# A change to a kernel

A Trainium2 kernel in raw Bass. Each change is traced through the code before it is run; then its result is given, and at the end why.

## The inputs

From the reference program:

~~~python
kernel_name = 'mk_decoder_preln_d2_seqx_r8_70d83c'
~~~

The reference program's inputs, by name, type and shape:

~~~text
x: float32 [8, 56, 128]
ctx_768: float32 [8, 1500, 96]
L0_attn_qkv_w: float32 [384, 128]
L0_attn_qkv_b: float32 [384]
L0_attn_kn_g: float32 [8]
L0_attn_kn_b: float32 [8]
L0_attn_vn_g: float32 [8]
L0_attn_vn_b: float32 [8]
L0_attn_temperature: float32 [16, 1, 1]
L0_attn_attn_bias: float32 [16, 8, 8]
L0_attn_p1_w: float32 [128, 128]
L0_attn_p1_b: float32 [128]
L0_attn_p2_w: float32 [128, 128]
L0_attn_p2_b: float32 [128]
L0_xattn_Wq: float32 [128, 128]
L0_xattn_bq: float32 [128]
L0_xattn_Wk: float32 [96, 128]
L0_xattn_bk: float32 [128]
L0_xattn_Wv: float32 [96, 128]
L0_xattn_bv: float32 [128]
L0_xattn_Wo: float32 [128, 128]
L0_xattn_bo: float32 [128]
L0_ffn_w_gate: float32 [384, 128]
L0_ffn_w_up: float32 [384, 128]
L0_ffn_w_down: float32 [128, 384]
L1_attn_Wp: float32 [128, 256]
L1_attn_bp: float32 [256]
L1_attn_g1: float32 [4, 256]
L1_attn_Whg: float32 [4, 256, 768]
L1_attn_bhg: float32 [4, 768]
L1_attn_Wo: float32 [4, 384, 256]
L1_attn_bo: float32 [4, 256]
L1_attn_g2: float32 [4, 256]
L1_attn_gf: float32 [256]
L1_attn_Wf: float32 [256, 128]
L1_attn_bf: float32 [128]
L1_xattn_g_x: float32 [128]
L1_xattn_b_x: float32 [128]
L1_xattn_g_c: float32 [96]
L1_xattn_b_c: float32 [96]
L1_xattn_Wq: float32 [128, 1024]
L1_xattn_Wk: float32 [96, 1024]
L1_xattn_Wv: float32 [96, 1024]
L1_xattn_Wo: float32 [1024, 128]
L1_ffn_w_gate: float32 [512, 128]
L1_ffn_w_up: float32 [512, 128]
L1_ffn_w_down: float32 [128, 512]
~~~

## The kernel

This version passes the check below. Parts that the changes do not touch are left out, as marked.

~~~python
import math
from contextlib import ExitStack
import concourse.bass as bass
from concourse import mybir
F32 = mybir.dt.float32
F32R = mybir.dt.float32r
BF16 = mybir.dt.bfloat16
I32 = mybir.dt.int32
ALU = mybir.AluOpType
ACT = mybir.ActivationFunctionType
AX = mybir.AxisListType
B, Q, C = 8, 56, 128
N = B * Q
TOK = 112
TT = N // TOK
S, CC = 1500, 96
KT, KP = 12, 125
CA = CC + 1
H = 16
HQ = H * Q
HALF = HQ // 2
NR = HQ // 128
D0, D1 = 8, 64
CLAMP = 10000.0
EPS = 1e-5
MAGIC = 1.5 * 2.0 ** 23
HID, DI = 256, 384
L = 4
I0, I1 = 384, 512
SB = 3
PB = 5
LAG = 3
HALVES = 2 * KT
CB = 3
EDGE = 1.25 * 2.0 ** -11
EDGE_AT = 504
TOP = 40.0
TOP_EXP = math.exp(TOP)
LN2 = 0.6931471805599453
EXP_LN_SET = "natural_log_exp_and_others"
VECTORS = [("L0_attn_qkv_b", 3), ("L0_attn_p1_b", 1), ("L0_attn_p2_b", 1), ("L0_xattn_bq", 1), ("L0_xattn_bo", 1),
# ... lines 42 to 44 left out
ROW_OF = {name: sum(k for _, k in VECTORS[:n]) for n, (name, _) in enumerate(VECTORS)}
ROWS = sum(k for _, k in VECTORS)
FINISH = {4: "den", 5: "spread"}
CENTRE, SQUARE, SQUARES, ROOT, SCALE = 22, 23, 0, 1, 3
SPLIT_Q = 4
def slots(turns, rows, shift):
    return {**{i: ("turn", r) for r, i in enumerate(turns)}, **{i: ("rows", r) for r, i in enumerate(rows)}, shift: ("shift", 0)}
PREP = [slots((5, 7, 8), (9, 11, 13, 15, 17, 18, 19), 21), slots((5, 7, 8), (9, 11, 13, 15, 16, 17, 19), 21)]
def decoder_kernel(nc, p, out):
    with ExitStack() as ctx:
        def sb(name, shape, dt=F32):
            return ctx.enter_context(nc.sbuf_tensor(name, shape, dt))
        made = {}
        def on(name):
            if name not in made:
                made[name] = ctx.enter_context(nc.semaphore(name))
            return made[name]
        ps = ctx.enter_context(nc.psum_tensor("ps", [128, 8 * 512], F32))
        def bank(n, cols=512, at=0):
            return ps[:, 512 * n + at:512 * n + at + cols]
# ... lines 65 to 77 left out
        HN = sb("HN", [128, 2, N])
        xtok = HN[0:TOK, :, :].rearrange("p k n -> p (k n)")[:, 0:TT * C].rearrange("p (t c) -> p t c", t=TT)
        X = sb("X", [128, N])
        Y = sb("Y", [128, N])
        Ypad = sb("Ypad", [128, B, 64])
        SQ = sb("SQ", [128, 2, N])
        RS = sb("RS", [128, N])
        LG = sb("LG", [128, N])
# ... lines 86 to 88 left out
        PM = sb("PM", [128, 3, N])
        PN = sb("PN", [128, 3, N])
        PO = sb("PO", [128, 3, N])
        PQ = sb("PQ", [128, 3, N])
        HH = sb("HH", [128, 2, N])
        vrows = sb("vrows", [ROWS, 128])
        vcols = sb("vcols", [128, ROWS])
        def vec(name, k=0, n=1):
            return vcols[:, ROW_OF[name] + k:ROW_OF[name] + k + n]
# ... lines 98 to 109 left out
        KV = PO[:, :, :].rearrange("p m n -> p (m n)")[:, 0:1024].rearrange("p (t c) -> p t c", t=4)
        KV2 = PN[:, :, :].rearrange("p m n -> p (m n)")[:, 0:1024].rearrange("p (t c) -> p t c", t=4)
        KVM = PM[:, :, :].rearrange("p m n -> p (m n)")[:, 0:1024].rearrange("p (b c) -> p b c", b=B)
# ... lines 113 to 117 left out
        KG = [sb("KG", [128, H, CA])] * 2
        VO = [sb("VO", [CA, H, 128])] * 2
# ... lines 120 to 124 left out
        CRAW = [raw[0:KP, i * KT * CC:(i + 1) * KT * CC].rearrange("p (t c) -> p t c", t=KT) for i in range(CB)]
        DG = sb("DG", [CC, CA])
        turned = sb("turned", [128, 8 * 128 + 8 * CA])
        VM = turned[:, 0:H * CA].rearrange("p (h c) -> p h c", h=H)
# ... lines 129 to 132 left out
        QT = wide_room[0:CA, :].rearrange("p (b n) -> p b n", b=B)
        whg = wide_room[:, 0:L * 4 * DI].rearrange("p (l k n) -> p l k n", l=L, k=2)
        QH = [sb(f"QH{i}", [CA, HQ], F32R) for i in range(2)]
        QL = [sb(f"QL{i}", [CA, HQ], F32R) for i in range(2)]
        CTH = [sb(f"CTH{i}", [CA, S], F32R) for i in range(2)]
        CTL = [sb(f"CTL{i}", [CA, S], F32R) for i in range(2)]
        q_size = SQ[0:CA, :, :].rearrange("p k n -> p (k n)").bitcast(BF16)[:, 0:HQ]
        c_size = sb("c_size", [CA, 1], BF16)
        shifted = SQ[0:CA, :, :].rearrange("p k n -> p (k n)")
        CX = [sb(f"CX{i}", [KP, KT, CA]) for i in range(2)]
        CSQ = PO[0:KP, :, :].rearrange("p m n -> p (m n)")[:, 0:KT * CC].rearrange("p (t c) -> p t c", t=KT)
        cst = sb("cst", [KP, 4, KT])
        PW = HALF + 1
        prob_room = sb("prob_room", [128, PB * PW + 2 * HQ])
        P = prob_room[0:KP, 0:PB * PW].rearrange("p (i n) -> p i n", i=PB)
        LB = [prob_room[0:KP, PB * PW + i * HQ:PB * PW + (i + 1) * HQ] for i in range(2)]
        wo = prob_room[:, 0:L * 3 * HID].rearrange("p (l k n) -> p l k n", l=L, k=3)
        MX = [sb(f"MX{i}", [128, NR]) for i in range(2)]
        DN = sb("DN", [128, NR])
        UB = UBroom[0:CA, :]
# ... lines 153 to 165 left out
        NH = N // 2
        half_of = [slice(NH * s, NH * s + NH) for s in range(2)]
        FG, ZG, ST, RL = [[t[:, :, :].rearrange("p m n -> p (m n)")[:, 3 * NH * s:3 * NH * (s + 1)].rearrange("p (m n) -> p m n", m=3)
# ... lines 169 to 172 left out
        def room(t, at, shape):
            n = shape[0] * shape[1]
            return t[0:TOK, :, :].rearrange("p m n -> p (m n)")[:, at:at + n].rearrange("p (a c) -> p a c", a=shape[0])
# ... lines 176 to 186 left out
        def load_ctx(sp, b):
            if b >= 2:
                sp.wait_ge(on("p_used"), HALVES * (b - 1))
            src = p["ctx_768"][b].rearrange("(t p) c -> p t c", p=KP)
            sp.dma_start(CX[b % 2][:, :, 0:CC], src).then_inc(on("ctx_loaded%d" % (b % 2)), 16)
# ... lines 192 to 238 left out
            def link(ins):
                step[0] += 1
                ins.then_inc(on("pool_step"), 1)
                pool.wait_ge(on("pool_step"), step[0])
            def diagonal(t, value):
                pool.memset(t, 0.0).then_inc(on("pool_step"), 1)
                step[0] += 1
                pool.wait_ge(on("pool_step"), step[0])
                link(pool.affine_select(out=t, in_=t, compare_op=ALU.not_equal, fill=value, base=0,
                                        pattern=[[-1, 128]], channel_multiplier=1))
# ... lines 249 to 275 left out
        def _(pe):
            pe.wait_ge(on("const_ready"), 1)
            mm = pe.matmul
            def flip(dst, src, idn=ident):
                k = src.shape[0]
                return pe.transpose(dst, src, idn[0:k, 0:k])
# ... lines 282 to 301 left out
            def norm(n, src):
                pe.wait_ge(on("ln_in"), n + 1)
                mm(bank(0, N), center[:, :], src, start=True, stop=True).then_inc(on("ln_centred"), 1)
                pe.wait_ge(on("ln_squared"), n + 1)
                mm(bank(1, N), mean128[:, :], SQ[:, 0, :], start=True, stop=True).then_inc(on("ln_var"), 1)
# ... lines 307 to 328 left out
            def heads_q(l, src):
                for h in range(H):
                    if h >= 4:
                        pe.wait_ge(on("qt_copied%d" % (h % 2)), (l * H + h - 4) // 2 + 1)
                    mm(bank(h % 4, N)[0:CA, :], KG[l][:, h, :], src, start=True, stop=True).then_inc(on("qt_made"), 1)
            def prep(l, b, step, first=False):
                g = l * B + b
                what, r = step
                if what == "turn":
                    if r == 0 and l == 0:
                        pe.wait_ge(on("ctx_loaded%d" % (b % 2)), 16 * (b // 2 + 1))
                    if r == 0 and l == 1:
                        pe.wait_ge(on("c_normal"), b + 1)
                    if b >= 1:
                        if g >= 2 and r == 0:
                            pe.wait_ge(on("den_inverse"), g - 1)
                        elif g >= 2:
                            pe.wait_ge(on("u_normal"), g - 1)
                    elif r == 0:
                        pe.wait_ge(on("qt_copied0"), (l + 1) * H // 2)
                        pe.wait_ge(on("qt_copied1"), (l + 1) * H // 2)
                    for j in range(4):
                        last = flip(bank((r + 2) % 3, KP, KP * j)[0:CA, :], CX[g % 2][:, 4 * r + j, :])
                    last.then_inc(on("ct_made"), 1)
                if what == "rows":
                    pe.wait_ge(on("ct_split"), 3 * (g + 1))
                    pe.wait_ge(on("q_split"), g + 1)
                    ahead = 2 if first else 1
                    if r >= ahead:
                        pe.wait_ge(on("max_ready"), NR * g + r - ahead + 1)
                    at = 3 * (r % 2) if first else 0
                    if r == NR - 1:
                        pe.wait_ge(on("q_size"), g + 1)
                        pe.wait_ge(on("c_size"), g + 1)
                        for n in range(NR):
                            mm(bank(2, 1, EDGE_AT + n), q_size[:, 128 * n:128 * n + 128], c_size[:, 0:1], start=True, stop=True)
                    for j in range(3):
                        last = mm(bank(at + j, 500), QH[g % 2][:, 128 * r:128 * r + 128], CTH[g % 2][:, 500 * j:500 * j + 500], start=True, stop=True)
                    last.then_inc(on("rows_made"), 1)
                if what == "shift":
                    pe.wait_ge(on("max_final"), g + 1)
                    for r in range(NR):
                        last = mm(ps[0:KP, 128 * r:128 * r + 128], MX[g % 2][:, r:r + 1].to_broadcast([128, KP]), negident[:, :], start=True, stop=True)
                    last.then_inc(on("shift_made"), 1)
            def scores(l, b, i):
                g = (l * B + b) * HALVES + i
                kt, half = i // 2, i % 2
                k = (l * B + b) % 2
                if i == 0:
                    pe.wait_ge(on("qs_ready"), l * B + b + 1)
                if g >= SB:
                    pe.wait_ge(on("p_made"), g - SB + 1)
                ch, cl = (t[k][:, KP * kt:KP * kt + KP] for t in (CTH, CTL))
                qh, ql = (t[k][:, HALF * half:HALF * half + HALF] for t in (QH, QL))
                dst = bank(3 + g % SB, HALF)[0:KP, :]
                mm(dst, ch, qh, start=True, stop=False)
                mm(dst, ch, ql, start=False, stop=False)
                mm(dst, cl, qh, start=False, stop=True).then_inc(on("s_made"), 1)
            def values(l, b, i):
                g = (l * B + b) * HALVES + i
                kt, half = i // 2, i % 2
                if l == 0:
                    pe.wait_ge(on("p_clipped"), g + 1)
                else:
                    pe.wait_ge(on("p_made"), g + 1)
                if i < 2 and g >= HALVES:
                    pe.wait_ge(on("u_copied"), 2 * (l * B + b) - 1 + half)
                n = HALF if l else PW
                mm(bank(6 + half, n)[0:CA, :], CX[(l * B + b) % 2][:, kt, :], P[:, g % PB, 0:n],
                   start=(kt == 0), stop=(kt == KT - 1)).then_inc(on("p_used"), 1)
            def finish(l, b, what):
                g = l * B + b
                if what == "den":
                    pe.wait_ge(on("u_copied"), 2 * (g + 1))
                    for r in range(NR):
                        last = mm(bank(2, 1, r), UB[:, 128 * r:128 * r + 128], pick_den[:, :], start=True, stop=True)
                    last.then_inc(on("den_made"), 1)
                if what == "spread":
                    pe.wait_ge(on("den_inverse"), g + 1)
                    for r in range(NR):
                        last = mm(ps[0:CA, 128 * r:128 * r + 128], DN[:, r:r + 1].to_broadcast([128, CA]), ident[:, :], start=True, stop=True)
                    last.then_inc(on("spread_made"), 1)
            def mlp_weights():
                pe.wait_ge(on("f0_quant"), 1)
                for n in range(3):
                    if n == 2:
                        pe.wait_ge(on("f0_copied"), 1)
                    for t in range(3):
                        last = flip(bank(6 + n % 2, 128, 128 * t), f0_w[:, n, 4 * t:4 * t + 4, :].rearrange("p j k -> p (j k)"))
                    last.then_inc(on("f0_made"), 1)
                pe.wait_ge(on("f1_abs"), 1)
                pe.wait_ge(on("f0_copied"), 3)
                mm(bank(6, 3), ones[:, :], f1_s[:, 0, :], start=True, stop=True).then_inc(on("f1_mean"), 1)
                pe.wait_ge(on("f1_quant"), 1)
                for n in range(3):
                    if n == 2:
                        pe.wait_ge(on("f1_copied"), 1)
                    for t in range(4):
                        last = flip(bank(6 + n % 2, 64, 64 * t).bitcast(BF16), f1_b[:, n, 128 * t:128 * t + 128], identb)
                    last.then_inc(on("f1_made"), 1)
            def attend(l):
                for step in PREP[l].values():
                    if l == 0 and step == ("rows", 2):
                        mlp_weights()
                    prep(l, 0, step, True)
                for b in range(B):
                    for i in range(HALVES):
                        scores(l, b, i)
                        if b or i >= LAG:
                            values(l, b - (i < LAG), (i - LAG) % HALVES)
                        if b and i in FINISH:
                            finish(l, b - 1, FINISH[i])
                        if b < B - 1 and i in PREP[l]:
                            prep(l, b + 1, PREP[l][i])
                for i in range(HALVES - LAG, HALVES):
                    values(l, B - 1, i)
                for what in FINISH.values():
                    finish(l, B - 1, what)
            norm(1, X[:, :])
            pe.wait_ge(on("y_ready"), 1)
            mm(bank(2, N), q0_w[:, :], Y[:, :], start=True, stop=True).then_inc(on("xq_made"), 1)
            pe.wait_ge(on("xq_ready"), 1)
            heads_q(0, Q0[:, :])
            attend(0)
            pe.wait_ge(on("u_normal"), B)
            pe.wait_ge(on("um_ready"), 1)
# ... lines 455 to 460 left out
            def peak(n):
                pe.wait_ge(on("peak_col"), n + 1)
                flip(bank(2, 128)[0:1, :], st[:, 0:1]).then_inc(on("peak_turned"), 1)
                pe.wait_ge(on("peak_one"), n + 1)
                mm(bank(2, 1, 256), ones[0:1, :], st[0:1, 1:2], start=True, stop=True).then_inc(on("peak_made"), 1)
            def x1_turn(weight, first, what, width, rhs):
                for n in range(8):
                    last = rhs(bank(first + n // 4, width, 128 * (n % 4)), weight[:, 128 * n:128 * n + 128])
                last.then_inc(on(what), 1)
# ... lines 470 to 509 left out
            last.then_inc(on("h_made"), 1)
            def sums(s, n):
                pe.wait_ge(on("rms_squared%d" % s), n + 1)
                for k in range(2):
                    last = mm(bank(6 + s, NH), ones[:, :], SQ[:, k, half_of[s]], start=(k == 0), stop=(k == 1))
                last.then_inc(on("rms_sum%d" % s), 1)
            def gates(s, i):
                pe.wait_ge(on("hn_ready%d" % s), i + 1)
                for n, m in enumerate((3, 4, 5, 0, 1, 2)):
                    for k in range(2):
                        last = mm(bank(3 * s + n // 2, NH, NH * (n % 2)), whg[:, i, k, 128 * m:128 * m + 128], HN[:, k, half_of[s]], start=(k == 0), stop=(k == 1))
                    if n % 2:
                        last.then_inc(on("hg_made%d" % s), 1)
            def gru(s, i):
                pe.wait_ge(on("scan_ready%d" % s), i + 1)
                for m in range(2):
                    for k in range(3):
                        last = mm(bank(3 * s, NH, NH * m), wo[:, i, k, 128 * m:128 * m + 128], ST[s][:, k, :], start=(k == 0), stop=(k == 2))
                last.then_inc(on("gru_made%d" % s), 1)
            sums(0, 0)
            sums(1, 0)
            for i in range(L):
                gates(0, i)
                gates(1, i)
                gru(0, i)
                sums(0, 2 * i + 1)
                gru(1, i)
                sums(0, 2 * i + 2)
                sums(1, 2 * i + 1)
                sums(1, 2 * i + 2)
            for s in range(2):
                pe.wait_ge(on("hn_ready%d" % s), L + 1)
                for k in range(2):
                    last = mm(bank(3 * s, NH), wf[:, k, :], HN[:, k, half_of[s]], start=(k == 0), stop=(k == 1))
                last.then_inc(on("hf_made"), 1)
            norm(4, X[:, :])
            norm(5, Y[:, :])
            pe.wait_ge(on("yx_ready"), 1)
            pe.wait_ge(on("vo_copied"), 2)
            heads_q(1, T1[:, :])
            attend(1)
# ... lines 551 to 559 left out
            for t in range(TT):
                pe.wait_ge(on("xq_quant"), t + 1)
                flip(bank(1, 56).bitcast(BF16), xq1[:, t, :], identb).then_inc(on("xq_turned"), 1)
                pe.wait_ge(on("xq_copied"), t + 1)
                for n in range(2):
# ... lines 565 to 575 left out
        def _(act):
# ... lines 577 to 592 left out
            def norm(n):
                act.wait_ge(on("ln_centred"), n + 1)
                fn(SQ[:, 0, :], bank(0, N), ACT.Square).then_inc(on("ln_squared"), 1)
                act.wait_ge(on("ln_var"), n + 1)
                fn(LG[:, :], bank(1, N), ACT.Ln, bias=col_eps[:, 0:1]).then_inc(on("ln_log"), 1)
                act.wait_ge(on("ln_log"), n + 1)
                fn(RS[:, :], LG[:, :], ACT.Exp, scale=-0.5).then_inc(on("ln_rstd"), 1)
# ... lines 600 to 612 left out
            def heads_q(l):
                for h in range(1, H, 2):
                    act.wait_ge(on("qt_made"), l * H + h + 1)
                    fn(QT[:, :, Q * h:Q * h + Q], bank(h % 4, N)[0:CA, :].rearrange("p (b q) -> p b q", b=B), ACT.Copy).then_inc(on("qt_copied1"), 1)
            def prep(l, b, step):
                g = l * B + b
                what, r = step
                if what == "turn":
                    act.wait_ge(on("ct_made"), 3 * g + r + 1)
                    if r == 0 and g >= 2:
                        act.wait_ge(on("s_made"), HALVES * (g - 1))
                    fn(CTH[g % 2][:, 500 * r:500 * r + 500], bank((r + 2) % 3, 500)[0:CA, :], ACT.Copy).then_inc(on("ct_high"), 1)
                if what == "rows" and r == 0:
                    if g:
                        act.wait_ge(on("qs_ready"), g)
                    if b == 0:
                        act.wait_ge(on("qt_copied0"), (l + 1) * H // 2)
                        act.wait_ge(on("qt_copied1"), (l + 1) * H // 2)
                    fn(q_size[:, :], QT[:, b, :], ACT.Abs).then_inc(on("q_size"), 1)
                if what == "shift" and l == 0:
                    act.wait_ge(on("shift_made"), g + 1)
                    act.wait_ge(on("qs_ready"), g + 1)
                    fn(LB[g % 2][:, :], ps[0:KP, 0:HQ], ACT.Exp, bias=col_clamp[0:KP, 0:1]).then_inc(on("lb_ready"), 1)
            def square(b):
                act.wait_ge(on("c_centred"), b + 1)
                fn(CSQ[:, :, :], CRAW[b % CB], ACT.Square).then_inc(on("c_square"), 1)
            def root(b):
                act.wait_ge(on("c_var"), b + 1)
                fn(cst[:, 2, :], cst[:, 1, :], ACT.Ln, scale=1.0 / CC, bias=col_eps[0:KP, 0:1]).then_inc(on("c_log"), 1)
                act.wait_ge(on("c_log"), b + 1)
                fn(cst[:, 3, :], cst[:, 2, :], ACT.Exp, scale=-0.5).then_inc(on("c_rstd"), 1)
            def main(l, b, i):
                g = (l * B + b) * HALVES + i
                act.wait_ge(on("s_made"), g + 1)
                if g >= PB:
                    act.wait_ge(on("p_used"), g - PB + 1)
                fn(P[:, g % PB, 0:HALF], bank(3 + g % SB, HALF)[0:KP, :], ACT.Exp, bias=col_top[0:KP, 0:1]).then_inc(on("p_made"), 1)
            def mlp_weights():
                for n in range(3):
                    act.wait_ge(on("f0_made"), n + 1)
                    fn(f0T[:, n, :], bank(6 + n % 2, 384), ACT.Copy).then_inc(on("f0_copied"), 1)
                for n in range(3):
                    act.wait_ge(on("f1_made"), n + 1)
                    fn(f1T[:, n, :, :].rearrange("p t c -> p (t c)"), bank(6 + n % 2, 256).bitcast(BF16), ACT.Copy).then_inc(on("f1_copied"), 1)
            def attend(l):
                if l:
                    square(0)
                    root(0)
                for step in PREP[l].values():
                    if l == 0 and step == ("rows", 2):
                        mlp_weights()
                    prep(l, 0, step)
                    if l and step == ("turn", 2):
                        square(1)
                        root(1)
                for b in range(B):
                    for i in range(HALVES):
                        main(l, b, i)
                        if l and b < B - 2 and i == SQUARE:
                            square(b + 2)
                        if l and 1 <= b < B - 1 and i == ROOT:
                            root(b + 1)
                        if b < B - 1 and i in PREP[l]:
                            prep(l, b + 1, PREP[l][i])
            norm(1)
            act.wait_ge(on("xq_made"), 1)
            fn(Q0[:, :], bank(2, N), ACT.Identity, bias=vec("L0_xattn_bq")).then_inc(on("xq_ready"), 1)
            heads_q(0)
            attend(0)
            norm(2)
            act.wait_ge(on("q1_turned"), 1)
            fn(q1T[:, :, :].rearrange("p t c -> p (t c)"), ps[:, 6 * 512:8 * 512], ACT.Copy).then_inc(on("q1_copied"), 1)
            act.wait_ge(on("k1_turned"), 1)
            fn(k1T[:, :, :], ps[:, 4 * 512:6 * 512].rearrange("p (t c) -> p t c", c=128)[:, :, 0:CA], ACT.Copy, scale=D1 ** -0.5).then_inc(on("k1_copied"), 1)
            act.wait_ge(on("v1_turned"), 1)
            fn(v1T[:, :, :], ps[:, 5 * 512:7 * 512].rearrange("p (t c) -> p t c", c=128)[:, :, 0:CA], ACT.Copy).then_inc(on("v1_copied"), 1)
            act.wait_ge(on("gate_quant"), 1)
            fn(PO[:, :, :], PN[:, :, :], ACT.Sigmoid).then_inc(on("gate_sig"), 1)
# ... lines 691 to 700 left out
            def squares(s, n):
                act.wait_ge(on("rms_in%d" % s), n + 1)
                fn(SQ[:, :, half_of[s]], HH[:, :, half_of[s]], ACT.Square).then_inc(on("rms_squared%d" % s), 1)
            def inverse(s, n):
                act.wait_ge(on("rms_max%d" % s), n + 1)
                fn(LG[:, half_of[s]], T1[:, half_of[s]], ACT.Ln, scale=2.0 ** 20).then_inc(on("rms_log%d" % s), 1)
                act.wait_ge(on("rms_log%d" % s), n + 1)
                fn(RS[:, half_of[s]], LG[:, half_of[s]], ACT.Exp, scale=-0.5, bias=col_rms[:, 0:1]).then_inc(on("rms_inverse%d" % s), 1)
            def gates(s, i):
                for n, m in enumerate((3, 4, 5, 0, 1, 2)):
                    act.wait_ge(on("hg_made%d" % s), 3 * i + n // 2 + 1)
                    src = bank(3 * s + n // 2, NH, NH * (n % 2))
                    bias = vec("L1_attn_bhg", 6 * i + m)
                    if m >= 3:
                        fn(FG[s][:, m - 3, :], src, ACT.Sigmoid, scale=-1.0, bias=r_nbhg[:, i, m - 3:m - 2])
                        fn(ZG[s][:, m - 3, :], src, ACT.Sigmoid, bias=bias)
                    else:
                        fn(ST[s][:, m, :], src, ACT.Sigmoid, bias=bias)
                        last = fn(RL[s][:, m, :], src, ACT.Relu, bias=bias)
                last.then_inc(on("gates_ready%d" % s), 1)
# ... lines 721 to 724 left out
            for i in range(L):
                gates(0, i)
                gates(1, i)
                act.preload_act_table_set(EXP_LN_SET)
                squares(0, 2 * i + 1)
                inverse(0, 2 * i + 1)
                squares(1, 2 * i + 1)
                squares(0, 2 * i + 2)
                inverse(1, 2 * i + 1)
                inverse(0, 2 * i + 2)
                squares(1, 2 * i + 2)
                inverse(1, 2 * i + 2)
            norm(4)
            norm(5)
            heads_q(1)
            attend(1)
            act.wait_ge(on("t_var"), 1)
            fn(tst[:, 2, :], tst[:, 1, :], ACT.Ln, scale=1.0 / C, bias=col_eps[0:TOK, 0:1]).then_inc(on("t_log"), 1)
            act.wait_ge(on("t_log"), 1)
            fn(tst[:, 3, :], tst[:, 2, :], ACT.Exp, scale=-0.5).then_inc(on("t_rstd"), 1)
            for t in range(TT):
                act.wait_ge(on("xq_turned"), t + 1)
                fn(xqT[:, t, :], bank(1, 56).bitcast(BF16), ACT.Copy).then_inc(on("xq_copied"), 1)
                act.wait_ge(on("gu1_made"), t + 1)
                act.wait_ge(on("gu_scale"), 1)
                fn(g1s[:, :], bank(5, I1)[0:TOK, :], ACT.Sigmoid, scale=tst[:, 6, t:t + 1]).then_inc(on("g1_sig"), 1)
                act.wait_ge(on("tq_turned"), t + 1)
                fn(tqT[:, :, :], ps[:, 7 * 512:7 * 512 + 256].bitcast(BF16).rearrange("p (j c) -> p j c", j=4)[:, :, 0:TOK], ACT.Copy).then_inc(on("tq_copied"), 1)
        @block.vector
        def _(dve):
            tt, ts, stt, red = dve.tensor_tensor, dve.tensor_scalar, dve.scalar_tensor_tensor, dve.tensor_reduce
            step = [0]
            def link(ins):
                step[0] += 1
                ins.then_inc(on("dve_step"), 1)
                dve.wait_ge(on("dve_step"), step[0])
            def norm(n, dst):
                dve.wait_ge(on("ln_rstd"), n + 1)
                return tt(dst, bank(0, N), RS[:, :], ALU.mult)
# ... lines 764 to 807 left out
            def heads_q(l):
                for h in range(0, H, 2):
                    dve.wait_ge(on("qt_made"), l * H + h + 1)
                    dve.tensor_copy(QT[:, :, Q * h:Q * h + Q], bank(h % 4, N)[0:CA, :].rearrange("p (b q) -> p b q", b=B)).then_inc(on("qt_copied0"), 1)
            def split_q(l, b):
                g = l * B + b
                if b == 0:
                    dve.wait_ge(on("qt_copied0"), (l + 1) * H // 2)
                    dve.wait_ge(on("qt_copied1"), (l + 1) * H // 2)
                if g >= 2:
                    dve.wait_ge(on("s_made"), HALVES * (g - 1))
                link(dve.tensor_copy(QH[g % 2][:, :], QT[:, b, :]))
                tt(QL[g % 2][:, :], QT[:, b, :], QH[g % 2][:, :].bitcast(F32), ALU.subtract).then_inc(on("q_split"), 1)
            def prep(l, b, step, first=False):
                g = l * B + b
                what, r = step
                if what == "turn":
                    dve.wait_ge(on("ct_high"), 3 * g + r + 1)
                    at = slice(500 * r, 500 * r + 500)
                    tt(CTL[g % 2][:, at], bank((r + 2) % 3, 500)[0:CA, :], CTH[g % 2][:, at].bitcast(F32), ALU.subtract).then_inc(on("ct_split"), 1)
                if what == "rows":
                    dve.wait_ge(on("rows_made"), NR * g + r + 1)
                    at = 1536 * (r % 2) if first else 0
                    red(MX[g % 2][:, r:r + 1], ps[:, at:at + 1536].rearrange("p (j c) -> p j c", j=3)[:, :, 0:500], AX.XY, ALU.max).then_inc(on("max_ready"), 1)
                    if r == 1:
                        red(c_size[:, 0:1], CTH[g % 2][:, :].bitcast(F32), AX.X, ALU.max, apply_absolute_value=True).then_inc(on("c_size"), 1)
                    if r == NR - 1:
                        dve.wait_ge(on("max_ready"), NR * (g + 1))
                        link(stt(MX[g % 2][:, :], bank(2, NR, EDGE_AT), EDGE, MX[g % 2][:, :], ALU.mult, ALU.add))
                        bound = CLAMP if l == 0 else 3.0e38
                        ts(MX[g % 2][:, :], MX[g % 2][:, :], bound, -bound, ALU.min, ALU.max).then_inc(on("max_final"), 1)
                if what == "shift":
                    dve.wait_ge(on("shift_made"), g + 1)
                    row = slice(CC, CA)
                    link(tt(shifted[row, :], ps[row, 0:HQ], QT[row, b, :], ALU.add))
                    link(dve.tensor_copy(QH[g % 2][row, :], shifted[row, :]))
                    tt(QL[g % 2][row, :], shifted[row, :], QH[g % 2][row, :].bitcast(F32), ALU.subtract).then_inc(on("qs_ready"), 1)
            def main(l, b, i):
                g = (l * B + b) * HALVES + i
                if l == 0:
                    if i == 0:
                        dve.wait_ge(on("lb_ready"), b + 1)
                    dve.wait_ge(on("p_made"), g + 1)
                    stt(P[:, g % PB, 0:HALF], P[:, g % PB, 0:HALF], TOP_EXP, LB[b % 2][:, HALF * (i % 2):HALF * (i % 2) + HALF], ALU.min, ALU.max).then_inc(on("p_clipped"), 1)
            def finish(l, b, what):
# ... lines 853 to 865 left out
                if what == "spread":
                    dve.wait_ge(on("spread_made"), g + 1)
                    stt(QT[:, b, :], UB[:, :], 1.0, ps[0:CA, 0:HQ], ALU.mult, ALU.mult, accum_out=nacc[:, b:b + 1]).then_inc(on("u_normal"), 1)
            def c_centre(b):
                cx = CRAW[b % CB]
                dve.wait_ge(on("c_loaded%d" % (b % CB)), 16 * (b // CB + 1))
                link(red(cst[:, 1, :], cx, AX.X, ALU.add))
                link(ts(cst[:, 0, :], cst[:, 1, :], 1.0 / CC, None, ALU.mult))
                tt(cx, cx, cst[:, 0, :].unsqueeze(2).to_broadcast([KP, KT, CC]), ALU.subtract).then_inc(on("c_centred"), 1)
            def c_squares(b):
                dve.wait_ge(on("c_square"), b + 1)
                red(cst[:, 1, :], CSQ[:, :, :], AX.X, ALU.add).then_inc(on("c_var"), 1)
            def c_scale(b):
                dve.wait_ge(on("c_rstd"), b + 1)
                dve.wait_ge(on("p_used"), HALVES * (B + b - 1))
                tt(CX[b % 2][:, :, 0:CC], CRAW[b % CB], cst[:, 3, :].unsqueeze(2).to_broadcast([KP, KT, CC]), ALU.mult).then_inc(on("c_normal"), 1)
            def mlp_weights():
                dve.wait_ge(on("f0_loaded"), 48)
                fw = f0_w[:, :, :, :].rearrange("p n j k -> p (n j) k")
                link(red(f0_s[:, 0, :], fw, AX.X, ALU.max, apply_absolute_value=True))
                link(ts(f0_s[:, 0, :], f0_s[:, 0, :], 1.0 / 7.0, 1e-12, ALU.mult, ALU.max))
                link(dve.reciprocal(f0_s[:, 1, :], f0_s[:, 0, :]))
                link(tt(fw, fw, f0_s[:, 1, :].unsqueeze(2).to_broadcast([128, 36, 32]), ALU.mult))
                link(ts(fw, fw, MAGIC, MAGIC, ALU.add, ALU.subtract))
                link(ts(fw, fw, 7.0, -8.0, ALU.min, ALU.max))
                tt(fw, fw, f0_s[:, 0, :].unsqueeze(2).to_broadcast([128, 36, 32]), ALU.mult).then_inc(on("f0_quant"), 1)
                dve.wait_ge(on("f1_loaded"), 48)
                red(f1_s[:, 0, :], f1_w[:, :, :], AX.X, ALU.add, apply_absolute_value=True).then_inc(on("f1_abs"), 1)
                dve.wait_ge(on("f1_mean"), 1)
                link(ts(f1_s[:, 1, :], bank(6, 3), 1.0 / (I1 * C), 1e-5, ALU.mult, ALU.max))
                link(dve.reciprocal(f1_s[:, 2, :], f1_s[:, 1, :]))
                for n in range(3):
                    last = ts(f1_w[:, n, :], f1_w[:, n, :], f1_s[:, 2, n:n + 1], MAGIC, ALU.mult, ALU.add)
                link(last)
                link(ts(f1_w[:, :, :], f1_w[:, :, :], MAGIC + 1.0, MAGIC - 1.0, ALU.min, ALU.max))
                ts(f1_b[:, :, :], f1_w[:, :, :], MAGIC, None, ALU.subtract).then_inc(on("f1_quant"), 1)
            def attend(l):
                if l:
                    c_centre(0)
                    c_squares(0)
                    c_scale(0)
                split_q(l, 0)
                for step in PREP[l].values():
                    prep(l, 0, step, True)
                    if l == 0 and step == ("turn", 2):
                        mlp_weights()
                    if l and step == ("turn", 2):
                        c_centre(1)
                        c_squares(1)
                for b in range(B):
                    for i in range(HALVES):
                        main(l, b, i)
                        if b < B - 1 and i == SPLIT_Q:
                            split_q(l, b + 1)
                        if b and i == LAG - 1:
                            finish(l, b - 1, "copy")
                        if b and i in FINISH:
                            finish(l, b - 1, FINISH[i])
                        if l and b < B - 1 and i == SCALE:
                            c_scale(b + 1)
                        if l and b < B - 2 and i == CENTRE:
                            c_centre(b + 2)
                        if l and 1 <= b < B - 1 and i == SQUARES:
                            c_squares(b + 1)
                        if b < B - 1 and i in PREP[l]:
                            prep(l, b + 1, PREP[l][i])
                for what in ("copy", *FINISH.values()):
                    finish(l, B - 1, what)
            ts(DG[:, 0:CC], ident[0:CC, 0:CC], vec("L1_xattn_g_c")[0:CC, :], None, ALU.mult).then_inc(on("dg_ready"), 1)
            dve.tensor_copy(DG[:, CC:CA], vec("L1_xattn_b_c")[0:CC, :]).then_inc(on("dg_ready"), 1)
            norm(1, Y[:, :]).then_inc(on("y_ready"), 1)
            heads_q(0)
            attend(0)
            dve.wait_ge(on("um_sum"), B)
            ts(um[:, :], um[:, :], 1.0 / S, None, ALU.mult).then_inc(on("um_ready"), 1)
# ... lines 941 to 949 left out
            def quant(n, t, dst=None):
                dst = t if dst is None else dst
                red(st[:, 0:1], t, AX.XY if len(t.shape) == 3 else AX.X, ALU.max, apply_absolute_value=True).then_inc(on("peak_col"), 1)
                dve.wait_ge(on("peak_turned"), n + 1)
                red(st[0:1, 1:2], bank(2, 128)[0:1, :], AX.X, ALU.max).then_inc(on("peak_one"), 1)
                dve.wait_ge(on("peak_made"), n + 1)
                link(ts(st[:, 2:3], bank(2, 1, 256), 1.0 / 32767.0, 1e-12, ALU.mult, ALU.max))
                link(dve.reciprocal(st[:, 3:4], st[:, 2:3]))
                link(ts(dst, t, st[:, 3:4], MAGIC, ALU.mult, ALU.add))
                link(ts(dst, dst, MAGIC + 32767.0, MAGIC - 32768.0, ALU.min, ALU.max))
                return ts(dst, dst, MAGIC, st[:, 2:3], ALU.subtract, ALU.mult)
# ... lines 961 to 991 left out
            def floor(s, n):
                dve.wait_ge(on("rms_sum%d" % s), n + 1)
                ts(T1[:, half_of[s]], bank(6 + s, NH), 1e-24, None, ALU.max).then_inc(on("rms_max%d" % s), 1)
            def scaled(s, n, gain, k0):
                dve.wait_ge(on("rms_inverse%d" % s), n + 1)
                dve.wait_ge(on("rms_in%d" % s), n + 1)
                for k in range(2):
                    last = stt(HN[:, k, half_of[s]], HH[:, k, half_of[s]], vec(gain, k0 + k), RS[:, half_of[s]], ALU.mult, ALU.mult)
                return last
            def scan(s, i):
                dve.wait_ge(on("gates_ready%d" % s), i + 1)
                f, z, g = FG[s], ZG[s], ST[s]
                link(stt(g, g, 0.5, RL[s], ALU.min, ALU.add))
                link(tt(z, z, g, ALU.mult))
                firsts = [t.rearrange("p m (b q) -> p (m b) q", q=Q)[:, :, 0:1] for t in (f, z)]
                link(tt(firsts[1], firsts[1], firsts[0], ALU.add))
                link(ts(firsts[0], firsts[0], 0.0, None, ALU.mult))
                flat = [t.rearrange("p m n -> p (m n)") for t in (f, z, g)]
                dve.tensor_tensor_scan(flat[2], flat[0], flat[1], 0.0, ALU.mult, ALU.add).then_inc(on("scan_ready%d" % s), 1)
            def add_gru(s, i):
                dve.wait_ge(on("gru_made%d" % s), i + 1)
                for m in range(2):
                    last = stt(HH[:, m, half_of[s]], bank(3 * s, NH, NH * m), vec("L1_attn_bo", 2 * i + m), HH[:, m, half_of[s]], ALU.add, ALU.add)
                last.then_inc(on("rms_in%d" % s), 1)
            def add_norm(s, i):
                link(scaled(s, 2 * i + 1, "L1_attn_g2", 2 * i))
                tt(HH[:, :, half_of[s]], HH[:, :, half_of[s]], HN[:, :, half_of[s]], ALU.add).then_inc(on("rms_in%d" % s), 1)
            def next_norm(s, i):
                gain, k0 = ("L1_attn_g1", 2 * i) if i < L else ("L1_attn_gf", 0)
                scaled(s, 2 * i, gain, k0).then_inc(on("hn_ready%d" % s), 1)
            for s in range(2):
                floor(s, 0)
            for s in range(2):
                next_norm(s, 0)
            for i in range(L):
                scan(0, i)
                add_gru(0, i)
                scan(1, i)
                floor(0, 2 * i + 1)
                add_norm(0, i)
                add_gru(1, i)
# ... lines 1033 to 1035 left out
                add_norm(1, i)
                floor(1, 2 * i + 2)
                next_norm(1, i + 1)
            for s in range(2):
                dve.wait_ge(on("hf_made"), s + 1)
                last = stt(X[:, half_of[s]], bank(3 * s, NH), vec("L1_attn_bf"), X[:, half_of[s]], ALU.add, ALU.add)
            last.then_inc(on("ln_in"), 1)
            norm(4, Y[:, :]).then_inc(on("ln_in"), 1)
            link(norm(5, T1[:, :]))
            ts(T1[:, :], T1[:, :], vec("L1_xattn_g_x"), vec("L1_xattn_b_x"), ALU.mult, ALU.add).then_inc(on("yx_ready"), 1)
            heads_q(1)
            attend(1)
            dve.wait_ge(on("xo_made"), 2)
            tt(X[:, :], X[:, :], bank(2, N), ALU.add).then_inc(on("ln_in"), 1)
# ... lines 1050 to 1055 left out
            link(tt(yo[:, :, :], xn1[:, :, :], xn1[:, :, :], ALU.mult))
            red(tst[:, 1, :], yo[:, :, :], AX.X, ALU.add).then_inc(on("t_var"), 1)
            dve.wait_ge(on("t_rstd"), 1)
            link(tt(xn1[:, :, :], xn1[:, :, :], wide(3), ALU.mult))
# ... lines 1060 to 1082 left out
def kernel(**inputs):
# ... lines 1084 to 1089 left out
    for name, value in inputs.items():
        a = _np.ascontiguousarray(value)
        arrays[f"in_{name}_dram"] = a
        aps[name] = nc.dram_tensor(f"in_{name}_dram", a.shape, _mybir.dt.from_np(a.dtype), kind="ExternalInput").ap()
    out = nc.dram_tensor("out_0_dram", (B, Q, C), _mybir.dt.float32, kind="ExternalOutput").ap()
# ... lines 1095 to 1098 left out
~~~

## The check

Each version is built for the chip and then run in the instruction-level simulator with its race detector on. The run must end, and the outputs must be finite and agree with the reference within bounds. A version can fail by a data race, a semaphore race, a deadlock, NaN or inf, wrong values, a read of memory that it has not written, or a refusal by the build. The simulator fills memory that was never written with NaN and refuses most reads of bytes that still belong to an earlier tile. The race detector takes semaphore waits and drains, with what follows from them, as order. Queue order serves between TensorE's matmuls and transposes, except in the row-tile case below; on another engine it does not order a compute instruction's write after an earlier compute instruction's read, whatever the distance. It also counts as data races, when nothing orders them, two engines on one PSUM bank and 32-partition quadrant, reads included; two matmuls from different row tiles of one tiling mode into one bank and quadrant; and two Pool instructions in which different Q7 cores both read or both write the same 16 partitions, the cores being counted from each operand's start partition. A wait on an engine's compute instruction covers its earlier compute instructions. Most reads of SBUF or PSUM bytes last written under another tensor's name are refused, padding included.

## Change 1, to the kernel above

~~~diff
--- before.py
+++ after.py
@@ -344,11 +344,8 @@
                             pe.wait_ge(on("den_inverse"), g - 1)
                         elif g >= 2:
                             pe.wait_ge(on("u_normal"), g - 1)
-                    elif r == 0:
-                        pe.wait_ge(on("qt_copied0"), (l + 1) * H // 2)
-                        pe.wait_ge(on("qt_copied1"), (l + 1) * H // 2)
                     for j in range(4):
-                        last = flip(bank((r + 2) % 3, KP, KP * j)[0:CA, :], CX[g % 2][:, 4 * r + j, :])
+                        last = flip(bank((r + 2) % 3 if b else 4 + r, KP, KP * j)[0:CA, :], CX[g % 2][:, 4 * r + j, :])
                     last.then_inc(on("ct_made"), 1)
                 if what == "rows":
                     pe.wait_ge(on("ct_split"), 3 * (g + 1))
@@ -370,6 +367,9 @@
                     for r in range(NR):
                         last = mm(ps[0:KP, 128 * r:128 * r + 128], MX[g % 2][:, r:r + 1].to_broadcast([128, KP]), negident[:, :], start=True, stop=True)
                     last.then_inc(on("shift_made"), 1)
+            def first_turns(l):
+                for r in range(3):
+                    prep(l, 0, ("turn", r))
             def scores(l, b, i):
                 g = (l * B + b) * HALVES + i
                 kt, half = i // 2, i % 2
@@ -427,7 +427,7 @@
                         last = flip(bank(6 + n % 2, 64, 64 * t).bitcast(BF16), f1_b[:, n, 128 * t:128 * t + 128], identb)
                     last.then_inc(on("f1_made"), 1)
             def attend(l):
-                for step in PREP[l].values():
+                for step in list(PREP[l].values())[3:]:
                     if l == 0 and step == ("rows", 2):
                         mlp_weights()
                     prep(l, 0, step, True)
@@ -448,6 +448,7 @@
             pe.wait_ge(on("y_ready"), 1)
             mm(bank(2, N), q0_w[:, :], Y[:, :], start=True, stop=True).then_inc(on("xq_made"), 1)
             pe.wait_ge(on("xq_ready"), 1)
+            first_turns(0)
             heads_q(0, Q0[:, :])
             attend(0)
             pe.wait_ge(on("u_normal"), B)
@@ -513,9 +514,9 @@
                 for k in range(2):
                     last = mm(bank(6 + s, NH), ones[:, :], SQ[:, k, half_of[s]], start=(k == 0), stop=(k == 1))
                 last.then_inc(on("rms_sum%d" % s), 1)
-            def gates(s, i):
+            def gates(s, i, tiles):
                 pe.wait_ge(on("hn_ready%d" % s), i + 1)
-                for n, m in enumerate((3, 4, 5, 0, 1, 2)):
+                for n, m in tiles:
                     for k in range(2):
                         last = mm(bank(3 * s + n // 2, NH, NH * (n % 2)), whg[:, i, k, 128 * m:128 * m + 128], HN[:, k, half_of[s]], start=(k == 0), stop=(k == 1))
                     if n % 2:
@@ -526,17 +527,21 @@
                     for k in range(3):
                         last = mm(bank(3 * s, NH, NH * m), wo[:, i, k, 128 * m:128 * m + 128], ST[s][:, k, :], start=(k == 0), stop=(k == 2))
                 last.then_inc(on("gru_made%d" % s), 1)
+            tiles = list(enumerate((3, 4, 5, 0, 1, 2)))
             sums(0, 0)
             sums(1, 0)
             for i in range(L):
-                gates(0, i)
-                gates(1, i)
+                gates(0, i, tiles[0:4])
+                if i:
+                    sums(1, 2 * i)
+                gates(0, i, tiles[4:6])
+                gates(1, i, tiles)
                 gru(0, i)
                 sums(0, 2 * i + 1)
                 gru(1, i)
                 sums(0, 2 * i + 2)
                 sums(1, 2 * i + 1)
-                sums(1, 2 * i + 2)
+            sums(1, 2 * L)
             for s in range(2):
                 pe.wait_ge(on("hn_ready%d" % s), L + 1)
                 for k in range(2):
@@ -544,6 +549,7 @@
                 last.then_inc(on("hf_made"), 1)
             norm(4, X[:, :])
             norm(5, Y[:, :])
+            first_turns(1)
             pe.wait_ge(on("yx_ready"), 1)
             pe.wait_ge(on("vo_copied"), 2)
             heads_q(1, T1[:, :])
@@ -621,7 +627,7 @@
                     act.wait_ge(on("ct_made"), 3 * g + r + 1)
                     if r == 0 and g >= 2:
                         act.wait_ge(on("s_made"), HALVES * (g - 1))
-                    fn(CTH[g % 2][:, 500 * r:500 * r + 500], bank((r + 2) % 3, 500)[0:CA, :], ACT.Copy).then_inc(on("ct_high"), 1)
+                    fn(CTH[g % 2][:, 500 * r:500 * r + 500], bank((r + 2) % 3 if b else 4 + r, 500)[0:CA, :], ACT.Copy).then_inc(on("ct_high"), 1)
                 if what == "rows" and r == 0:
                     if g:
                         act.wait_ge(on("qs_ready"), g)
@@ -633,6 +639,9 @@
                     act.wait_ge(on("shift_made"), g + 1)
                     act.wait_ge(on("qs_ready"), g + 1)
                     fn(LB[g % 2][:, :], ps[0:KP, 0:HQ], ACT.Exp, bias=col_clamp[0:KP, 0:1]).then_inc(on("lb_ready"), 1)
+            def first_turns(l):
+                for r in range(3):
+                    prep(l, 0, ("turn", r))
             def square(b):
                 act.wait_ge(on("c_centred"), b + 1)
                 fn(CSQ[:, :, :], CRAW[b % CB], ACT.Square).then_inc(on("c_square"), 1)
@@ -655,16 +664,10 @@
                     act.wait_ge(on("f1_made"), n + 1)
                     fn(f1T[:, n, :, :].rearrange("p t c -> p (t c)"), bank(6 + n % 2, 256).bitcast(BF16), ACT.Copy).then_inc(on("f1_copied"), 1)
             def attend(l):
-                if l:
-                    square(0)
-                    root(0)
-                for step in PREP[l].values():
+                for step in list(PREP[l].values())[3:]:
                     if l == 0 and step == ("rows", 2):
                         mlp_weights()
                     prep(l, 0, step)
-                    if l and step == ("turn", 2):
-                        square(1)
-                        root(1)
                 for b in range(B):
                     for i in range(HALVES):
                         main(l, b, i)
@@ -677,6 +680,7 @@
             norm(1)
             act.wait_ge(on("xq_made"), 1)
             fn(Q0[:, :], bank(2, N), ACT.Identity, bias=vec("L0_xattn_bq")).then_inc(on("xq_ready"), 1)
+            first_turns(0)
             heads_q(0)
             attend(0)
             norm(2)
@@ -728,14 +732,20 @@
                 act.preload_act_table_set(EXP_LN_SET)
                 squares(0, 2 * i + 1)
                 inverse(0, 2 * i + 1)
+                squares(0, 2 * i + 2)
                 squares(1, 2 * i + 1)
-                squares(0, 2 * i + 2)
+                inverse(0, 2 * i + 2)
                 inverse(1, 2 * i + 1)
-                inverse(0, 2 * i + 2)
                 squares(1, 2 * i + 2)
                 inverse(1, 2 * i + 2)
+                if i in (1, 3):
+                    square(i // 2)
+                if i == 2:
+                    root(0)
+            root(1)
             norm(4)
             norm(5)
+            first_turns(1)
             heads_q(1)
             attend(1)
             act.wait_ge(on("t_var"), 1)
@@ -824,12 +834,12 @@
                 if what == "turn":
                     dve.wait_ge(on("ct_high"), 3 * g + r + 1)
                     at = slice(500 * r, 500 * r + 500)
-                    tt(CTL[g % 2][:, at], bank((r + 2) % 3, 500)[0:CA, :], CTH[g % 2][:, at].bitcast(F32), ALU.subtract).then_inc(on("ct_split"), 1)
+                    tt(CTL[g % 2][:, at], bank((r + 2) % 3 if b else 4 + r, 500)[0:CA, :], CTH[g % 2][:, at].bitcast(F32), ALU.subtract).then_inc(on("ct_split"), 1)
                 if what == "rows":
                     dve.wait_ge(on("rows_made"), NR * g + r + 1)
                     at = 1536 * (r % 2) if first else 0
                     red(MX[g % 2][:, r:r + 1], ps[:, at:at + 1536].rearrange("p (j c) -> p j c", j=3)[:, :, 0:500], AX.XY, ALU.max).then_inc(on("max_ready"), 1)
-                    if r == 1:
+                    if r == 1 and b or r == 0 and not b:
                         red(c_size[:, 0:1], CTH[g % 2][:, :].bitcast(F32), AX.X, ALU.max, apply_absolute_value=True).then_inc(on("c_size"), 1)
                     if r == NR - 1:
                         dve.wait_ge(on("max_ready"), NR * (g + 1))
@@ -842,6 +852,9 @@
                     link(tt(shifted[row, :], ps[row, 0:HQ], QT[row, b, :], ALU.add))
                     link(dve.tensor_copy(QH[g % 2][row, :], shifted[row, :]))
                     tt(QL[g % 2][row, :], shifted[row, :], QH[g % 2][row, :].bitcast(F32), ALU.subtract).then_inc(on("qs_ready"), 1)
+            def first_turns(l):
+                for r in range(3):
+                    prep(l, 0, ("turn", r))
             def main(l, b, i):
                 g = (l * B + b) * HALVES + i
                 if l == 0:
@@ -900,18 +913,11 @@
                 link(ts(f1_w[:, :, :], f1_w[:, :, :], MAGIC + 1.0, MAGIC - 1.0, ALU.min, ALU.max))
                 ts(f1_b[:, :, :], f1_w[:, :, :], MAGIC, None, ALU.subtract).then_inc(on("f1_quant"), 1)
             def attend(l):
-                if l:
-                    c_centre(0)
-                    c_squares(0)
-                    c_scale(0)
                 split_q(l, 0)
-                for step in PREP[l].values():
+                if l == 0:
+                    mlp_weights()
+                for step in list(PREP[l].values())[3:]:
                     prep(l, 0, step, True)
-                    if l == 0 and step == ("turn", 2):
-                        mlp_weights()
-                    if l and step == ("turn", 2):
-                        c_centre(1)
-                        c_squares(1)
                 for b in range(B):
                     for i in range(HALVES):
                         main(l, b, i)
@@ -934,6 +940,7 @@
             ts(DG[:, 0:CC], ident[0:CC, 0:CC], vec("L1_xattn_g_c")[0:CC, :], None, ALU.mult).then_inc(on("dg_ready"), 1)
             dve.tensor_copy(DG[:, CC:CA], vec("L1_xattn_b_c")[0:CC, :]).then_inc(on("dg_ready"), 1)
             norm(1, Y[:, :]).then_inc(on("y_ready"), 1)
+            first_turns(0)
             heads_q(0)
             attend(0)
             dve.wait_ge(on("um_sum"), B)
@@ -998,11 +1005,13 @@
                 for k in range(2):
                     last = stt(HN[:, k, half_of[s]], HH[:, k, half_of[s]], vec(gain, k0 + k), RS[:, half_of[s]], ALU.mult, ALU.mult)
                 return last
-            def scan(s, i):
+            def values(s, i):
                 dve.wait_ge(on("gates_ready%d" % s), i + 1)
-                f, z, g = FG[s], ZG[s], ST[s]
+                z, g = ZG[s], ST[s]
                 link(stt(g, g, 0.5, RL[s], ALU.min, ALU.add))
                 link(tt(z, z, g, ALU.mult))
+            def scan(s):
+                f, z, g = FG[s], ZG[s], ST[s]
                 firsts = [t.rearrange("p m (b q) -> p (m b) q", q=Q)[:, :, 0:1] for t in (f, z)]
                 link(tt(firsts[1], firsts[1], firsts[0], ALU.add))
                 link(ts(firsts[0], firsts[0], 0.0, None, ALU.mult))
@@ -1024,9 +1033,11 @@
             for s in range(2):
                 next_norm(s, 0)
             for i in range(L):
-                scan(0, i)
+                values(0, i)
+                scan(0)
+                values(1, i)
                 add_gru(0, i)
-                scan(1, i)
+                scan(1)
                 floor(0, 2 * i + 1)
                 add_norm(0, i)
                 add_gru(1, i)
@@ -1036,6 +1047,12 @@
                 add_norm(1, i)
                 floor(1, 2 * i + 2)
                 next_norm(1, i + 1)
+                if i in (0, 2):
+                    c_centre(i // 2)
+                else:
+                    c_squares(i // 2)
+                if i == 2:
+                    c_scale(0)
             for s in range(2):
                 dve.wait_ge(on("hf_made"), s + 1)
                 last = stt(X[:, half_of[s]], bank(3 * s, NH), vec("L1_attn_bf"), X[:, half_of[s]], ALU.add, ALU.add)
@@ -1043,6 +1060,7 @@
             norm(4, Y[:, :]).then_inc(on("ln_in"), 1)
             link(norm(5, T1[:, :]))
             ts(T1[:, :], T1[:, :], vec("L1_xattn_g_x"), vec("L1_xattn_b_x"), ALU.mult, ALU.add).then_inc(on("yx_ready"), 1)
+            first_turns(1)
             heads_q(1)
             attend(1)
             dve.wait_ge(on("xo_made"), 2)
~~~

### Trace

1. The diff in order.
   - PE `prep`: batch 0's turns move to banks 4, 5, 6 and lose the `qt_copied0/1` waits.
   - PE, ACT and DVE gain `first_turns(l)`, called before `heads_q`. `attend` skips the three turns.
   - PE `gates` is split by tiles. `sums(1, 2i)` slides into the next trip (bank 7), and `sums(1, 2*L)` follows the loop.
   - ACT: `turn` copies use banks 4 to 6. The layer-1 `square`/`root` calls leave `attend` for the L loop: `square(0)` at i=1, `root(0)` at i=2, `square(1)` at i=3, then `root(1)`. `squares`/`inverse` are reordered.
   - DVE: `turn` banks change. `c_size` is made at r=0 for batch 0. `mlp_weights` comes before the rows. `scan` splits into `values` and `scan`. `c_centre(0)`, `c_squares(0)`, `c_centre(1)`, `c_squares(1)` run at i=0,1,2,3, with `c_scale(0)` at i=2 after `c_centre(1)`. They touch `cst`, `CSQ`, `CRAW`, `CX`.

2. First turns, layer 1: are banks 4, 5, 6 free? Banks 4 and 5 belonged to `gates(1, 3)` and bank 6 to `sums(0, 8)`. ACT's reads end in `gates_ready1`, which DVE `values(1, 3)` takes; bank 6 is read by `floor(0, ..)` on DVE. PE `norm(4, ..)` waits `ln_in` 5, which DVE raises after all of these. The banks are free. In layer 0 the earlier users of banks 4 to 6 lie in left-out lines, so that part stays undetermined.

3. Do the removed `qt_copied` waits leave banks 0 to 2 open? After `heads_q`, PE rows r=0 writes banks 0 to 2 after `q_split` g+1. DVE `split_q(l, 0)` first waits both `qt_copied0` and `qt_copied1` at (l+1)*8, so both engines' reads of banks 0 to 3 precede `q_split`. Rows r=1 writes banks 3 to 5, and `ct_split` 3*(g+1) covers the turn reads. This closes.

4. Operand buffers of the early turns. Layer 1, g=8: `CX[0]` comes from `c_scale(0)`, and PE waits `c_normal` 1. `c_scale(0)` waits `p_used` 24*7 = 168, covering layer 0's batches 0 to 6; batch 7 uses `CX[1]`. ACT's write to `CTH[0]` waits `s_made` 168, which covers its last scores use, batch 6. Good.

5. Can DVE `mlp_weights` before rows deadlock? It waits `f1_mean`, which PE issues at its ("rows", 2) step. Before it PE needs only rows 0 and 1: `ct_split` 3 and `q_split` 1, both already raised. With `first`, those two rows wait for no `max_ready`. PE's `c_size` wait comes at r=6. DVE then drains rows 0 and 1. No cycle.

6. Does the delayed `sums(1, 2i+2)` deadlock? At trip i+1 PE needs `hn_ready0` i+2, from `next_norm(0, i+1)`, which needs `inverse(0, 2i+2)`. ACT issues that before `inverse(1, 2i+2)`; its input comes from PE `sums(0, 2i+2)`, issued in trip i. PE then runs `sums(1, 2i+2)` for ACT's `inverse(1, 2i+2)`. For i=3 the trailing `sums(1, 8)` serves. DVE lines 1033 to 1035 are left out. The printed parts form no cycle.

7. The split minGRU. `values(1, i)` touches the s=1 halves and waits `gates_ready1`; both its steps are linked, and `scan(1)` follows `add_gru(0, i)`. Its operands are the former ones. Closed.

8. Now `cst`, by trip.
   - i=0, DVE: `c_centre(0)` sums into `cst[:, 1, :]`, scales into `cst[:, 0, :]` and raises `c_centred` to 1.
   - i=1, ACT: `square(0)` writes `CSQ`. DVE: `c_squares(0)` waits `c_square` 1, writes `cst[:, 1, :]`, `c_var` = 1.
   - i=2, ACT: after `inverse(1, 6)`, `root(0)` waits `c_var` 1 and reads `cst[:, 1, :]` in the Ln, raising `c_log`, then `c_rstd`.
   - i=2, DVE: after `next_norm(1, 3)`, `c_centre(1)` runs `link(red(cst[:, 1, :], cx, AX.X, ALU.add))`.
   Question: what holds this write behind ACT's read of the variance sums?

9. The waits before that write. `c_centre(1)` itself waits only `c_loaded1` >= 16, a DMA semaphore. `next_norm(1, 3)` calls `scaled(1, 6, ..)`, waiting `rms_inverse1` 7 and `rms_in1` 7. `rms_inverse1` 7 is raised by `inverse(1, 6)`, which ACT issues just before `root(0)`, so it covers nothing of `root(0)`. `floor(1, 6)` is earlier still. The semaphores that would show the read done, `c_log` and `c_rstd`, are reached by DVE only in `c_scale(0)`, placed after `c_centre(1)`. The former `attend(1)` ran `c_scale(0)` before `c_centre(1)`, so its `c_rstd` wait ordered the pair.

10. In the other direction, is `root(0)` held behind `c_centre(1)`? ACT waits only `c_var` 1, raised a trip earlier. The pair is unordered both ways on every schedule. If DVE's write comes first, the Ln takes raw feature sums instead of variances, some possibly negative, with NaN or wrong values as a consequence.

11. `CSQ` sits in `PO`. DVE `c_squares(0)` reads it at the end of i=1, while ACT goes straight from `square(0)` to `gates(0, 2)`, writing FG, ZG, ST, RL. PE's matmuls for those gates need `hn_ready0` 3, given by DVE before `c_squares(0)`. If one of the four tiles is `PO`, that is an earlier unordered pair. The list naming them is left out, so this is a second suspicion; step 9 does not depend on it.

12. Weighing: banks and queue orders hold where printed, and no deadlock appears before trip i=2. The `cst[:, 1, :]` write against ACT's Ln read is unordered on every schedule, and the detector should report it before any output is compared. The possible `PO` overlap points to the same class. The forecast is a data race.

Verdict before the run: it fails with a data race (chance of passing: 4 in 100).

### Result

The version failed with a data race.

~~~text
RaceCondition: Single-core race (core 0)
WRITE(PO) without proper synchronization with prior op WRITE(PO) which is Activation instruction #375, but this WRITE is only synchronized with Activation instructions through #373.
Prior Instruction I-5481 : ACT Activation wait:S[c_centred]>=1 out=[dt.float32@PO_set:[[1344, 125], [1, 1152]]] in=[dt.float32@raw_set:[[4096, 125], [1, 1152]], 0, 1, 0] func=ActivationFunctionType.Square  update:S[c_square]++1
Current Instruction I-5492 : ACT Activation wait:S[hg_made0]>=8 out=[dt.float32@PO_set:[[1344, 128], [1, 224]]] in=[dt.float32@ps_set+736:[[4096, 128], [1, 224]], dt.float32@vcols_set+43:[[64, 128], [1, 1]], 1, 0] func=ActivationFunctionType.Sigmoid 
~~~

## Trying a fix

Step 11 only suspected this overlap; the message confirms it. The prior write, Activation instruction #375, is `square(0)` filling `CSQ` in PO at trip 1. The current write waits `hg_made0` >= 8 and reads ps+736: trip 2, `gates(0, 2)`, n = 3, m = 0, so the `ST[0]` line shows PO to be ST's room. It is synchronized only through #373. Moving `square(0)` into the loop set this off. DVE `c_squares(0)` must also have read the squares before ST returns. A repair can hold `gates(0, 2)` until `c_var` reaches 1, which covers both the square and its reader; moving `CSQ` would need another room. Step 9's separate `cst` race remains: `c_scale(0)` must precede `c_centre(1)`.

~~~diff
--- before.py
+++ after.py
@@ -728,4 +728,6 @@
             inverse(1, 0)
             for i in range(L):
+                if i == 2:
+                    act.wait_ge(on("c_var"), 1)
                 gates(0, i)
                 gates(1, i)
@@ -1048,10 +1050,10 @@
                 floor(1, 2 * i + 2)
                 next_norm(1, i + 1)
+                if i == 2:
+                    c_scale(0)
                 if i in (0, 2):
                     c_centre(i // 2)
                 else:
                     c_squares(i // 2)
-                if i == 2:
-                    c_scale(0)
             for s in range(2):
                 dve.wait_ge(on("hf_made"), s + 1)
~~~

`c_var` 1 follows DVE's wait for `c_square` 1 and its read of `CSQ`, so both precede ST's next writes. `c_scale(0)` waits `c_rstd`, which puts `root(0)` before `c_centre(1)`. Neither wait closes a cycle: `c_squares(0)` needs only work that ACT issued in trip 1, and `root(0)` needs only `c_var` 1. After `square(1)`, `root(1)` waits `c_var` 2 itself. The remaining risk is left-out room aliases and context loads reached later; a pass is likely. Chance of passing: 77 in 100.

The patched version passed the check.

The run confirms that the patched version passes in the simulator; it was not run on a chip. Both hunks went in together, so neither is proven alone. The wait cures the fault by ordering the pair and DVE's read between. It holds more than it must: FG and ZG writes at n = 0 to 2 wait too, though a wait before n = 3, where ST is first written, would serve (not run). "needs only work that ACT issued in trip 1" omits `sums(1, 4)` in PE's trip 2; there it stands behind only the first four tiles of `gates(0, 2)`, which need no trip-2 work of ACT, so no cycle follows.

## Why change 1 failed

By the check's rule, queue order serves only on TensorE, so the write of `CSQ` by `square(0)` and the later write of `ST[0]`, both on ACT, need a wait or a drain between them. Before the change, the context squaring followed all gates.

On a chip ScalarE's queue is strict FIFO by the Trainium skill's PSUM page, so this ACT pair alone may be harmless. The code still harms: DVE's `c_squares(0)` reads `CSQ` with nothing holding `gates(0, 2)` back, so variances can be summed from gate values (not run).

The trace in hindsight. The outcome was reached by a different main cause: steps 8 to 10 rest on `cst[:, 1, :]`, while the message names `PO`. Step 11 had the right buffer and moment, but paired DVE's read with ACT's gate writes and left the overlap open, because the line naming the rooms of FG, ZG, ST and RL is left out. The message settles that a gate tile lies in `PO`.

Step 12 is false where it says of the `cst` pair that "the detector should report it before any output is compared": the run stopped without naming it, since the reported pair, at the start of trip i=2, was met first. The `cst` fault stands by the printed waits, but no run showed it; the patched version orders both pairs. Steps 2 and 6 left layer 0's bank users and lines 1033 to 1035 open; the patched version reports nothing there.

To carry over. When work on an aliased scratch buffer is hoisted into an earlier loop, list every tile sharing its bytes and check that each access to them, before and after, is ordered against the scratch write, and each write to them against its readers, by a wait or a drain or by what follows from one.
